# A change to a kernel

A Trainium2 kernel in raw Bass. Each change is traced through the code before it is run; then its result is given, and at the end why.

## The inputs

The reference program's inputs, by name, type and shape:

~~~text
L0_attn_inputs: float32 [4, 1024, 128]
L0_attn_nu_log: float32 [128]
L0_attn_theta_log: float32 [128]
L0_attn_B_re: float32 [128, 128]
L0_attn_B_im: float32 [128, 128]
L0_attn_C_re: float32 [128, 128]
L0_attn_C_im: float32 [128, 128]
L0_attn_D: float32 [128]
L0_attn_gamma_log: float32 [128]
L0_ffn_router_w: float32 [8, 128]
L0_ffn_router_b: float32 [8]
L0_ffn_w1: float32 [8, 1024, 128]
L0_ffn_b1: float32 [8, 1024]
L0_ffn_w2: float32 [8, 128, 512]
L0_ffn_b2: float32 [8, 128]
~~~

## The kernel

This version passes the check below. Parts that the changes do not touch are left out, as marked.

~~~python
from contextlib import ExitStack
from itertools import islice
import concourse.bass as bass
from concourse import mybir
FP32 = mybir.dt.float32
FP16 = mybir.dt.float16
I32 = mybir.dt.int32
ACT = mybir.ActivationFunctionType
ALU = mybir.AluOpType
AX = mybir.AxisListType.X
P = 128
BATCH, SEQ = 4, 1024
TOK = BATCH * SEQ
GT = SEQ // P
NE, HID, TOPK = 8, 512, 2
HB = HID // P
SLOT = 256
NTILE = TOPK * TOK // SLOT + NE - 1
REG = TOK + SLOT
ROWW = P + 2
WS = 16.0
OUTSIDE = 1 << 20
BIG = 3.0e38
# ... lines 24 to 27 left out
EPS = 1e-5
BUFS = 4
LAG = 2
# ... lines 31 to 37 stand in the diff
LATE = BATCH - 1
RANKED, LISTED = 5, 10
HALVES = 2 * BATCH
SEGS = HALVES * NE
WHOLE = [max(0, (TOPK * SEQ // 2 * (h + 1) - NE * (SLOT - 1) + SLOT - 1) // SLOT) for h in range(HALVES - 1)]
# ... lines 43 to 48 stand in the diff
NC = SEQ // CHUNK
CQ = GT // CHUNK
TURNS = SEQ.bit_length() - 1
def macaron_block(nc, x, nu_log, theta_log, b_re, b_im, c_re_t, c_im_t, d_vec, gamma_log,
                  router_t, router_b, w1_t, b1_t, w2_t, b2, out):
    ctx = ExitStack()
    with ctx:
        def sb(name, shape, dt=FP32):
            return ctx.enter_context(nc.sbuf_tensor(name, shape, dt))
        def sem(name):
            return ctx.enter_context(nc.semaphore(name))
# ... lines 60 to 62 left out
        yin = sb("yin", [P, 2, TOPK, GT, P])
        xn = sb("xn", [P, 2, GT, P])
        xnt = sb("xnt", [P, 3, SEQ])
        rows = sb("rows", [P, TOPK, BATCH, GT, ROWW])
# ... lines 67 to 71 left out
        ident = sb("ident", [P, P])
        before = sb("before", [P, P], FP16)
        ones16 = sb("ones16", [P, P], FP16)
        w1h = sb("w1h", [P, NE * 2 * HID], FP16)
# ... lines 76 to 82 stand in the diff
                      for i in range(2)]
        gate_flat, act_flat = [arena[:, 2 * part + i * HB * SLOT:2 * part + (i + 1) * HB * SLOT] for i in range(2)]
        gate, act = [b.rearrange("p (j s) -> p j s", j=HB) for b in (gate_flat, act_flat)]
# ... lines 86 to 107 stand in the diff
        wk = sb("wk", [P, TOPK, GT])
        slotf = sb("slotf", [P, GT, NE])
        slot1 = sb("slot1", [P, TOPK, GT])
        at_slot = sb("at_slot", [P, TOPK, GT, NE])
# ... lines 112 to 123 left out
        tile_row = sb("tile_row", [P, 1])
        entry = sb("entry", [P, NTILE])
        entry_i = sb("entry_i", [SEGS, NTILE], I32)
# ... lines 127 to 135 stand in the diff
        toff_i = sb("toff_i", [SEGS, 2, NTILE], I32)
        tex_i = sb("tex_i", [SEGS, 2, NTILE], I32)
# ... lines 138 to 144 stand in the diff
        padrow = sb("padrow", [P, 2, ROWW])
        meta = sb("meta", [P, METAS, 2, 2])
        meta_i = meta[:, :, :, :].bitcast(I32)
        xt_t = sb("xt_t", [P, STEP, 2, SLOT], FP16)
        yout = sb("yout", [P, OUTS, 2, P])
        b_pow = sb("b_pow", [P, 2, CHUNK, P])
        bt_pow = sb("bt_pow", [P, 2, CHUNK, P])
# ... lines 152 to 166 left out
        def yin_of(f, g):
            if g < 2:
                return yin[:, g, :, :, :]
            if f == 0:
# ... lines 171 to 181 stand in the diff
        up_ps, y_ps, t_ps = bank[0:4], bank[4:6], bank[6:8]
        up_ring = up_ps + [t_ps[1], t_ps[0]]
        rows16 = rows[:, :, :, :, 0:P].bitcast(FP16)
        halves_dram = [r.bitcast(FP16) for r in rows_dram]
# ... lines 186 to 198 stand in the diff
        s_chosen = sem("s_chosen")
        s_btab = sem("s_btab")
# ... lines 201 to 208 left out
        s_lg = sem("s_lg")
        s_dif = sem("s_dif")
        s_edif = sem("s_edif")
        s_oh = sem("s_oh")
        s_rank = sem("s_rank")
        s_slot = sem("s_slot")
        s_sent = [sem(f"s_sent{h}") for h in range(HALVES)]
# ... lines 216 to 221 left out
        s_chain = sem("s_chain")
        s_xt = [sem(f"s_xt{i}") for i in range(STEP)]
        s_meta = [sem(f"s_meta{i}") for i in range(STEP)]
        s_up = [sem(f"s_up{j}") for j in range(HB)]
        s_gate = [sem(f"s_gate{j}") for j in range(HB)]
        s_act = [sem(f"s_act{j}") for j in range(HB)]
# ... lines 228 to 231 left out
        s_landed = sem("s_landed")
        s_done = sem("s_done")
# ... lines 234 to 240 stand in the diff
        s_bt = sem("s_bt")
        s_bu = sem("s_bu")
# ... lines 243 to 252 left out
        number = {inst: n for n, inst in enumerate(order)}
# ... lines 254 to 271 left out
        def up_bank(f, t, j):
            return up_ring[up_turn[f, t, j]]
# ... lines 274 to 279 stand in the diff
        def list_row(n):
            return t_ps[1][0:SEGS, SEGS:SEGS + NTILE] if n == 2 else list_ps[0:SEGS, 0:NTILE]
        def bias_of(n):
            lo, hi = list_of[n]
            at = (t_ps[1] if n == 2 else list_ps)[:, P:P + 2 * HB * (hi - lo)]
            return at.rearrange("p (j t) -> p j t", j=2 * HB)
        list_of = [(0, NTILE), (0, KNOWN), (KNOWN, NTILE)]
        def wait(eng, semaphore, value):
            if not (isinstance(value, int) and value <= 0):
                eng.wait_ge(semaphore, value)
        def expert_tiles(f, tile):
            for t in range(NTILE):
                tile(t, lambda u: f * NTILE + t + u, lambda u, each: each * sent_before(f, t + u))
        block = ctx.enter_context(nc.Block())
# ... lines 294 to 302 stand in the diff
                    sp.dma_start(xres[:, g, ts, :], x[g].rearrange("(p t) d -> p t d", p=P)[:, ts, :])\
                        .then_inc(s_xin[g], 16)
# ... lines 305 to 318 stand in the diff
                    row0 = sp.value_load(pad_i[0:1, f, e:e + 1], min_val=0, max_val=NE * REG - SLOT)
                    sp.dma_start(rows_dram[f][bass.ds(row0, SLOT), :].rearrange("(p r) w -> p r w", r=2),
# ... lines 321 to 324 left out
                def load(t, n, dma):
                    if f > 0 and t == KNOWN:
                        sp.wait_ge(s_tab, 3)
                    row0 = sp.value_load(toff_i[0:1, f, t:t + 1], min_val=0, max_val=NE * REG)
                    for h in range(HALVES):
                        if t == FIRST_OF[h]:
                            sp.wait_ge(s_sent[h], 16 * SENDS * (f + 1))
                    if t == FIRST_OF[HALVES - 1]:
                        sp.wait_ge(s_pad, 16 * (NE + 1) * (f + 1))
                    wait(sp, s_up[HB - 1], n(1 - STEP))
                    sp.dma_start_transpose(xt_t[:, t % STEP, :, :], halves_dram[f][bass.ds(row0, SLOT), 0:2 * P])\
                        .then_inc(s_xt[t % STEP], 16)
                    wait(sp, s_ysent[t % OUTS], 32 * sent_before(f, t + OUTS - METAS, OUTS))
# ... lines 338 to 340 left out
                    if f > 0 and t == KNOWN - NE:
                        sp.wait_ge(s_ends, 1)
# ... lines 343 to 348 left out
                if f == 0:
                    sp.wait_ge(s_turn, 1)
                sp.wait_ge(s_done, f + 1)
                for g in range(BATCH):
                    if g < LATE:
                        tiles = sp.value_load(done_i[0:1, f, g:g + 1], min_val=1, max_val=2 * NTILE)
                        sp.wait_ge(s_landed, tiles)
                    else:
                        sp.wait_ge(s_landed, (f + 1) * NTILE)
                    if g == 2:
                        sp.wait_ge(s_down, (f + 1) * NTILE)
# ... lines 360 to 363 left out
            for g in range(BATCH):
                sp.wait_ge(s_x1, BATCH + g + 1)
                sp.dma_start(out[g].rearrange("(p t) d -> p t d", p=P), xres[:, g, :, :]).then_inc(s_out, 16)
            sp.wait_ge(s_out, 16 * BATCH)
        @block.gpsimd
        def _(pool):
            pool.memset(ident[:, :], 0.0).then_inc(s_pool, 1)
            pool.memset(before[:, :], 1.0).then_inc(s_pool, 1)
            pool.iota(rev_i[:, 0:NE], pattern=[[-1, NE]], base=NE, channel_multiplier=0).then_inc(s_pool, 1)
            pool.iota(rev_i[:, NE:2 * NE], pattern=[[REG, NE]], base=0, channel_multiplier=0).then_inc(s_pool, 1)
            pool.iota(rev_i[:, 2 * NE:], pattern=[[1, 1]], base=0, channel_multiplier=1).then_inc(s_pool, 1)
# ... lines 375 to 381 left out
            pool.memset(ones16[:, :], 1.0).then_inc(s_pool, 1)
# ... lines 383 to 385 left out
            def send_row(f, g, i):
                half, k, t = i // SENDS, i % SENDS // (GT // 2), i // SENDS * (GT // 2) + i % (GT // 2)
# ... lines 388 to 394 stand in the diff
                    out=rows_dram[f], out_offset=bass.IndirectOffsetOnAxis(ap=slot_i[:, k, f, g, t:t + 1], axis=0),
                    in_=rows[:, k, g, t, :], in_offset=None).then_inc(s_sent[2 * g + half], 16)
# ... lines 397 to 430 left out
        def _(act_e):
            def normalise(n):
                kind, f, g = order[n]
                act_e.wait_ge(s_rstd, n + 1)
                if n >= 2:
                    act_e.wait_ge(s_tr, 2 * (n - 1))
                    kind2, f2, g2 = order[n - 2]
                    if kind2 == "ffn":
                        act_e.wait_ge(s_low, f2 * BATCH + g2 + 1)
                for t in range(GT):
                    ins = nc.scalar.activation(xn[:, n % 2, t, :], xres[:, g, t, :], ACT.Identity,
                                               scale=rstd[:, n % 2, t:t + 1], bias=shift[:, n % 2, t:t + 1])
                    if t % 4 == 3:
                        ins.then_inc(s_xn, 1)
            def transposed(n):
                kind, f, g = order[n]
                if kind == "ffn" and f * BATCH + g > 0:
                    act_e.wait_ge(s_logit, f * BATCH + g)
                if kind == "lru" and g >= 2:
                    act_e.wait_ge(s_cx, 2 * (g - 1))
                for c in range(2):
                    act_e.wait_ge(s_tr, 2 * n + c + 1)
                    nc.scalar.copy(xnt[:, xnt_of(n), c * HALF:(c + 1) * HALF], t_ps[c][:, :]).then_inc(s_xnt, 1)
            def high_part(f, g):
                n = number["ffn", f, g]
                act_e.wait_ge(s_xn, 2 * n + 2)
                if f > 0:
                    for half in range(2):
                        act_e.wait_ge(s_sent[2 * g + half], 16 * SENDS)
                nc.scalar.copy(rows16[:, 0, g, :, 0:P], xn[:, n % 2, :, :]).then_inc(s_hi, 1)
# ... lines 461 to 465 left out
                nc.scalar.activation(unused[:, n:n + 1], ones8[:, 0:1], function)
            def second_row(f, g):
# ... lines 468 to 509 stand in the diff
                nc.scalar.copy(bias[:, :, lo:hi], bias_of(n)).then_inc(s_bias, 1)
            def gates(f, t, j, n):
                act_e.wait_ge(s_up[j], n(1))
                nc.scalar.activation(gate[:, j, :], up_bank(f, t, j)[:, 0:SLOT], ACT.Silu, scale=1.0 / WS,
                                     bias=bias[:, j, t:t + 1]).then_inc(s_gate[j], 1)
            def act_high(t, half, n):
                act_e.wait_ge(s_act[2 * half + 1], n(1))
                if half == 0:
                    wait(act_e, s_down, n(1 - BUFS))
                nc.scalar.copy(acth[:, t % BUFS, 2 * half:2 * half + 2, :],
                               act[:, 2 * half:2 * half + 2, :]).then_inc(s_acth[half], 1)
            def weighted(f, t, n, dma):
                act_e.wait_ge(s_meta[t % STEP], dma(STEP, 16))
                wait(act_e, s_ysent[t % OUTS], 32 * sent_before(f, t, OUTS))
                act_e.wait_ge(s_down, n(1))
# ... lines 525 to 528 left out
            def tile(f, t, n, dma):
                if f > 0 and t == KNOWN:
                    act_e.wait_ge(s_bias, 3)
# ... lines 532 to 546 left out
            for f in range(2):
                if f > 0:
                    table_for(ACT.Exp, 2)
                    for i in range(2):
                        act_e.wait_ge(s_btr, i + 1)
                        nc.scalar.copy(bt_pow[:, i, :, :].rearrange("p k d -> p (k d)"), y_ps[i][:, :]).then_inc(s_bt, 1)
                    act_e.wait_ge(s_btr, 3)
                    nc.scalar.copy(k_lag[:, :, :].rearrange("p k d -> p (k d)"), up_ps[3][:, :]).then_inc(s_bt, 1)
# ... lines 555 to 567 left out
                act_e.wait_ge(s_bias, f + 1)
                if f > 0:
                    normalise(number["ffn", 1, LATE])
                act_e.wait_ge(s_tab, f + 1)
# ... lines 572 to 576 left out
        def _(dve):
            count = [0]
            def link(ins):
                count[0] += 1
                ins.then_inc(s_chain, 1)
                dve.wait_ge(s_chain, count[0])
            def linked(ins):
                count[0] += 1
                ins.then_inc(s_chain, 1)
                done = count[0]
                yield
                dve.wait_ge(s_chain, done)
            def together(*chains):
                chains = list(chains)
                while chains:
                    for chain in list(chains):
                        if next(chain, "ended") == "ended":
                            chains.remove(chain)
            V = nc.vector
            def over_e(a):
                return a.unsqueeze(2).to_broadcast([P, GT, NE])
            def over_t(a):
                return a.unsqueeze(1).to_broadcast([P, GT, NE])
# ... lines 600 to 606 stand in the diff
            V.memset(round_up[:, HALVES - 1, :], float(SLOT - 1))
            V.memset(whole[:, 0, :], 0.0)
# ... lines 609 to 614 left out
            for h in range(HALVES):
                V.scalar_tensor_tensor(place[:, h * NE:(h + 1) * NE], rev_f[:, NE:2 * NE], float(NE), rev_f[:, 0:NE],
# ... lines 617 to 632 stand in the diff
                    ins = V.bn_stats(bn[:, t, :], xres[:, g, t, :])
                link(ins)
# ... lines 635 to 637 left out
            def scales(n, count):
# ... lines 639 to 658 left out
            def row_parts(f, g):
                n = number["ffn", f, g]
# ... lines 661 to 690 stand in the diff
                if (f, g) == (1, LATE):
                    yield from exponential(edif[:, q % 2, :], dif[:, q % 2, :], GT)
                else:
                    dve.wait_ge(s_edif, q + 1)
                yield from linked(V.tensor_scalar(den[:, :], edif[:, q % 2, :], 1.0, 2.0 * WS * WS, ALU.add, ALU.mult))
                yield from linked(V.reciprocal(wk[:, 0, :], den[:, :]))
                yield from linked(V.tensor_tensor(wk[:, 1, :], wk[:, 0, :], edif[:, q % 2, :], ALU.mult))
                for k in range(TOPK):
                    ins = V.tensor_copy(rows[:, k, g, :, P + 1:P + 2], wk[:, k, :].unsqueeze(2))
                yield from linked(ins)
            def slots(f, g):
                q = f * BATCH + g
                dve.wait_ge(s_rank, q + 1)
                yield from linked(V.tensor_tensor(slotf[:, :, :],
# ... lines 705 to 711 stand in the diff
                yield from linked(ins)
                for k in range(TOPK):
                    ins = V.tensor_copy(slot_i[:, k, f, g, :], slot1[:, k, :])
                ins.then_inc(s_slot, 1)
            def weights_and_slots(f, g):
                together(row_weights(f, g), slots(f, g))
            def tile_table(n, seqs):
# ... lines 719 to 729 left out
                flat = whole[:, :, :].rearrange("p g e -> p (g e)")
# ... lines 731 to 746 left out
            def tile_list(n, f):
                lo, hi = list_of[n]
                dve.wait_ge(s_listed, n + 1)
                yield from linked(V.tensor_copy(entry_i[:, lo:hi], list_row(n)[:, lo:hi]))
                ins = V.tensor_scalar(tex_i[:, f, lo:hi], entry_i[:, lo:hi], NE - 1, None, ALU.bitwise_and)
                V.tensor_scalar(toff_i[:, f, lo:hi], entry_i[:, lo:hi], NE.bit_length() - 1, None,
                                ALU.logical_shift_right).then_inc(s_tab, 1)
                yield from linked(ins)
                yield from linked(V.tensor_scalar(of_expert[:, lo:hi], tex_i[:, f, lo:hi], expert_at[:, :], None,
                                                  ALU.is_equal))
                V.tensor_tensor(chosen[:, :, lo:hi], of_expert[:, lo:hi].unsqueeze(1).to_broadcast([SEGS, 2 * HB, hi - lo]),
# ... lines 758 to 769 stand in the diff
                yield from linked(V.tensor_scalar(t, src, -87.0, 88.0, ALU.max, ALU.min))
                yield from linked(V.tensor_scalar(k_i, t, LOG2_E, None, ALU.mult))
# ... lines 772 to 787 left out
            angle, turns, half, square, sine, cosine, c_all, s_all = [trig[:, i, :] for i in range(8)]
# ... lines 789 to 926 left out
            def measured(n):
                kind, f, g = order[n]
                dve.wait_ge(s_xin[g], 32)
                for t in range(GT):
                    ins = V.bn_stats(bn[:, t, :], xres[:, g, t, :])
                    if t < GT - 1:
                        yield
                yield from linked(ins)
                for t in range(GT):
                    ins = V.bn_aggr(mv[:, n % 4, t, :], bn[:, t, :])
                    if t < GT - 1:
# ... lines 938 to 972 stand in the diff
                yield 6
                yield from choose(1, LATE)
# ... lines 975 to 988 left out
            def activate(f, t, j, n):
                wait(dve, s_actl[j // 2], n(0))
# ... lines 991 to 993 left out
            def act_low(t, half, n):
                dve.wait_ge(s_acth[half], n(1))
                h2 = slice(2 * half, 2 * half + 2)
                V.tensor_tensor(actl[:, t % BUFS, h2, :], act[:, h2, :], acth[:, t % BUFS, h2, :],
                                ALU.subtract).then_inc(s_actl[half], 1)
            def tile(f, t, n, dma):
# ... lines 1000 to 1014 left out
                activate(f, t, 3, n)
                if f == 0 and t > 0:
# ... lines 1017 to 1024 stand in the diff
                        add_outputs(0, g)
                        statistics(number["lru", 0, g])
# ... lines 1027 to 1031 left out
                    for g in range(BATCH):
                        ffn = number["ffn", 1, g]
# ... lines 1034 to 1057 left out
        def _(pe):
            T = nc.tensor
            def transpose_rows(n):
                for c in range(2):
                    pe.wait_ge(s_xn, 2 * n + c + 1)
                    if n >= 1:
                        pe.wait_ge(s_xnt, 2 * (n - 1) + c + 1)
                    for j in range(4):
                        ins = T.transpose(t_ps[c][:, j * P:(j + 1) * P], xn[:, n % 2, 4 * c + j, :], ident[:, :])
# ... lines 1067 to 1073 stand in the diff
                        pe.wait_ge(s_xnt, 2 * n + (2 if (f, g) == (1, LATE) else 1))
                    if t == GT // 2:
                        pe.wait_ge(s_xnt, 2 * n + 2)
                    ins = T.matmul(logit_bank(f, g)[:, t * NE:(t + 1) * NE], xnt[:, 2, t * P:(t + 1) * P], rwt[:, :],
                                   start=True, stop=True)
                ins.then_inc(s_logit, 1)
            def rank(f, g):
                q = f * BATCH + g
                pe.wait_ge(s_oh, q + 1)
                n = {(0, LATE): 0, (1, LATE - 1): 1, (1, LATE): 2}.get((f, g))
                if n is not None:
                    pe.wait_ge(s_lg, q + 1)
                    T.matmul(count_bank(n)[:, 0:2 * (g + 1) * NE], ones16[:, :],
                             seen[:, f, 1:2 * g + 3, :].rearrange("p g e -> p (g e)"),
                             start=True, stop=True).then_inc(s_cnt, 1)
                if q >= 1:
                    pe.wait_ge(s_slot, q)
                ranks = rank_bank(g)[:, 0:GT * NE].rearrange("p (t e) -> p t e", e=NE)
                T.matmul(ranks, before[:, :], oh[:, q % 2, :, :], start=True, stop=False)
                for t in range(GT - 1):
                    m = GT - 1 - t
                    T.matmul(ranks[:, t + 1:, :], ones16[:, :],
                             oh[:, q % 2, t, :].unsqueeze(1).to_broadcast([P, m, NE]), start=False, stop=False)
                T.matmul(ranks, ones16[:, :], seen[:, f, 2 * g, :].unsqueeze(1).to_broadcast([P, GT, NE]),
                         start=False, stop=True).then_inc(s_rank, 1)
            def tile_row_of(n):
                pe.wait_ge(s_entry, n + 1)
                T.matmul(list_row(n), ones32[:, :], entry[:, :], start=True, stop=True).then_inc(s_listed, 1)
            def bias_rows():
                pe.wait_ge(s_b1u, 1)
                T.transpose(y_ps[0][0:SEGS, 0:P], b1g[:, :, :].rearrange("p e j -> p (e j)"), ident[:, :])\
                    .then_inc(s_b1t, 1)
            def tile_biases(n):
                lo, hi = list_of[n]
# ... lines 1108 to 1110 left out
                T.matmul(bias_of(n), b1t[0:SEGS, :], chosen[:, :, lo:hi], start=True, stop=True).then_inc(s_btab, 1)
# ... lines 1112 to 1114 left out
                             start=True, stop=True)
            pe.wait_ge(s_pool, 9)
# ... lines 1117 to 1129 stand in the diff
                pe.wait_ge(s_bpow, 1)
                pe.wait_ge(s_yout, NTILE)
# ... lines 1132 to 1178 left out
            def up(e_reg, f, t, j):
                for half in range(2):
                    at = pe.snap(e_reg * (2 * HID) + (half * HID + j * P))
                    if half == 0:
                        if up_before[f, t, j] is not None:
                            f_before, t_before, j_before = up_before[f, t, j]
                            pe.wait_ge(s_act[j_before], f_before * NTILE + t_before + 1)
# ... lines 1186 to 1189 left out
                    T.matmul(o, w1h[:, bass.ds(at, P)], xt_t[:, t % STEP, 1, :], start=False, stop=False)
                    ins = T.matmul(o, w1l[:, bass.ds(at, P)], xt_t[:, t % STEP, 0, :], start=False, stop=True)
# ... lines 1192 to 1205 stand in the diff
                    rs = slice(r * P, (r + 1) * P)
                    T.matmul(o, acth[:, t % BUFS, c, rs], w2h[:, bass.ds(at, P)], start=False, stop=False)
# ... lines 1208 to 1212 left out
            for f in range(2):
                b = f * NTILE
                if f > 0:
# ... lines 1216 to 1224 left out
                    for g in range(BATCH):
# ... lines 1226 to 1235 left out
                        if g + 2 < BATCH:
                            transpose_rows(number["lru", 0, g + 2])
# ... lines 1238 to 1245 stand in the diff
                for t in range(NTILE + LAG):
                    if t < NTILE:
# ... lines 1248 to 1300 left out
~~~

## The check

Each version is built for the chip and then run in the instruction-level simulator with its race detector on. The run must end, and the outputs must be finite and agree with the reference within bounds. A version can fail by a data race, a semaphore race, a deadlock, NaN or inf, wrong values, a read of memory that it has not written, or a refusal by the build. The simulator fills memory that was never written with NaN and refuses most reads of bytes that still belong to an earlier tile.

## Change 1, to the kernel above

~~~diff
--- before.py
+++ after.py
@@ -31,7 +31,7 @@
 STEP = 4
 BURSTS = {5: 8, 6: 8}
 METAS, OUTS = 16, 8
-STAGED = 4
+STAGED = 6
 AHEAD_2 = 10
 FIRST_PAUSE, SECOND_PAUSE = 6, 12
 APART = 3
@@ -43,6 +43,7 @@
 FIRST_OF = [0] + WHOLE
 KNOWN = WHOLE[2 * LATE - 1]
 SENDS = TOPK * GT // 2
+NLOW = 32
 NOWHERE = NE * NE * REG + NE - 1
 HALF = SEQ // 2
 CHUNK = 4
@@ -76,7 +77,7 @@
         w1l = sb("w1l", [P, NE * 2 * HID], FP16)
         w2h = sb("w2h", [P, NE * HB * P], FP16)
         w2l = sb("w2l", [P, NE * HB * P], FP16)
-        wst = sb("wst", [P, STAGED, 2 * HID + HB * P])
+        wst = sb("wst", [P, STAGED, 2 * HID])
         arena = wst[:, :, :].rearrange("p i w -> p (i w)")
         part = BUFS * HB * SLOT // 2
         acth, actl = [arena[:, i * part:(i + 1) * part].bitcast(FP16).rearrange("p (i j s) -> p i j s", i=BUFS, j=HB)
@@ -86,22 +87,24 @@
         b1g = sb("b1g", [P, NE, 2 * HB])
         b1t = sb("b1t", [P, P])
         bias = sb("bias", [P, 2 * HB, NTILE])
-        b2p = sb("b2p", [P, NE * P], FP16)
+        b2q = sb("b2q", [P, P], FP16)
+        of_pair = sb("of_pair", [P, NE])
+        pick_e = sb("pick_e", [P, NE, P], FP16)
         rwt = sb("rwt", [P, NE])
         rbb = sb("rbb", [P, NE])
         rev_i = sb("rev_i", [P, 2 * NE + 1], I32)
         rev_f = sb("rev_f", [P, 2 * NE + 1])
         dest_i = sb("dest_i", [P, TOPK, BATCH, GT], I32)
-        lg = sb("lg", [P, GT, NE])
-        m1 = sb("m1", [P, GT])
-        m2 = sb("m2", [P, GT])
-        rr = sb("rr", [P, GT])
-        oh1 = sb("oh1", [P, GT, NE])
-        oh2 = sb("oh2", [P, GT, NE])
-        tmp8 = sb("tmp8", [P, GT, NE])
+        lg = sb("lg", [P, 2, GT, NE])
+        m1 = sb("m1", [P, 2, GT])
+        m2 = sb("m2", [P, 2, GT])
+        rr = sb("rr", [P, 2, GT])
+        oh1 = sb("oh1", [P, 2, GT, NE])
+        oh2 = sb("oh2", [P, 2, GT, NE])
+        tmp8 = sb("tmp8", [P, 2, GT, NE])
         oh = sb("oh", [P, 2, GT, NE], FP16)
         seen = sb("seen", [P, 2, HALVES + 1, NE], FP16)
-        seen1 = sb("seen1", [P, 2, NE])
+        seen1 = sb("seen1", [P, 2, 2, NE])
         dif = sb("dif", [P, 2, GT])
         edif = sb("edif", [P, 2, GT])
         den = sb("den", [P, GT])
@@ -127,9 +130,9 @@
         of_expert = sb("of_expert", [SEGS, NTILE])
         of_block = sb("of_block", [SEGS, 2 * HB])
         expert_at = sb("expert_at", [SEGS, 1])
-        row_i = sb("row_i", [P, 2], I32)
+        row_i = sb("row_i", [P, 3], I32)
+        of_low = sb("of_low", [P, 1])
         of_row = sb("of_row", [SEGS, 1])
-        chosen = sb("chosen", [SEGS, 2 * HB, NTILE])
         ones32 = sb("ones32", [P, SEGS])
         ones8 = sb("ones8", [P, NE])
         unused = sb("unused", [P, 4])
@@ -138,7 +141,6 @@
         pad_i = sb("pad_i", [P, 2, NE], I32)
         needed_i = sb("needed_i", [P, LATE, NE], I32)
         needed = sb("needed", [P, LATE, NE])
-        lacks = sb("lacks", [P, LATE, HALVES - 1, NE], FP16)
         lacking = sb("lacking", [P, LATE, HALVES - 1])
         done = sb("done", [P, LATE])
         done_i = sb("done_i", [P, 2, LATE], I32)
@@ -171,11 +173,22 @@
                 half = arena[:, (g - 2) * TOPK * SEQ:(g - 1) * TOPK * SEQ]
                 return half.rearrange("p (k t d) -> p k t d", k=TOPK, t=GT)
             return xn[:, :, :, :] if g == 2 else xnt[:, 0:2, :].rearrange("p k (t d) -> p k t d", t=GT)
-        b2b = yin[0:2, 0, :, :, :].rearrange("p k t d -> p k (t d)")
-        b2h = yin[0:2, 1, :, :, :].rearrange("p k t d -> p k (t d)").bitcast(FP16)
+        w2st = yin[:, :, :, :, :].rearrange("p i k t d -> p (i k t d)")
+        def w1st(e):
+            if e < STAGED:
+                return wst[:, e, :]
+            flat = yout[:, :, :, :].rearrange("p i r d -> p (i r d)")
+            return flat[:, (e - STAGED) * 2 * HID:(e - STAGED + 1) * 2 * HID]
         rot = [gate_flat[:, i * NC:(i + 1) * NC] for i in range(4)]
         yre, yim = [act_flat[:, i * NC:(i + 1) * NC] for i in range(2)]
+        picks = pick_e[:, :, :].rearrange("p e d -> p (e d)")
         yin_flat = yin[:, :, :, :, :].rearrange("p i k t d -> p (i k t d)")
+        b2s = bt_pow[:, 1, 0, :]
+        b2m = bt_pow[:, 1, 1, :].bitcast(FP16)[:, 0:P]
+        lacks = bt_pow[:, 1, 2:4, :].rearrange("p k d -> p (k d)")[:, 0:LATE * (HALVES - 1) * NE]\
+            .rearrange("p (g h e) -> p g h e", g=LATE, h=HALVES - 1)
+        chosen = bt_pow[0:SEGS, 0, :, :].rearrange("p k d -> p (k d)")[:, 0:2 * HB * NTILE]\
+            .rearrange("p (j t) -> p j t", j=2 * HB)
         scaled = [yin_flat[:, i * P:(i + 1) * P] for i in range(2 * (2 * CHUNK - 1))]
         turned = [yin_flat[:, (i + 8) * NC:(i + 9) * NC] for i in range(2)]
         bank = [ctx.enter_context(nc.psum_tensor(f"bank{i}", [P, 512], FP32)) for i in range(8)]
@@ -186,13 +199,18 @@
         logit_ps, rank_ps, count_ps, list_ps = bank[2], bank[3], bank[0], bank[1]
         s_xin = [sem(f"s_xin{g}") for g in range(BATCH)]
         s_small = sem("s_small")
-        s_w = [sem(f"s_w{i}") for i in range(STAGED)]
+        s_w1 = [sem(f"s_w1_{e}") for e in range(NE)]
+        s_w2 = sem("s_w2")
+        s_pick = sem("s_pick")
+        s_picked = sem("s_picked")
         s_route = sem("s_route")
         s_pool = sem("s_pool")
         s_b2 = sem("s_b2")
         s_ones = sem("s_ones")
-        s_wh = sem("s_wh")
-        s_wl = sem("s_wl")
+        s_w1h = sem("s_w1h")
+        s_w1l = sem("s_w1l")
+        s_w2h = sem("s_w2h")
+        s_w2l = sem("s_w2l")
         s_b1u = sem("s_b1u")
         s_b1t = sem("s_b1t")
         s_b1c = sem("s_b1c")
@@ -234,7 +252,7 @@
         s_ysent = [sem(f"s_ysent{i}") for i in range(OUTS)]
         s_yin = [[sem(f"s_yin{g}_{k}") for k in range(TOPK)] for g in range(BATCH)]
         s_x1 = sem("s_x1")
-        s_row = sem("s_row")
+        s_row = [[sem(f"s_row{g}_{h}") for h in range(2)] for g in range(BATCH)]
         s_bpow = sem("s_bpow")
         s_turn = sem("s_turn")
         s_btr = sem("s_btr")
@@ -274,6 +292,8 @@
         def rank_bank(g):
             return t_ps[0] if g == LATE else rank_ps
         def logit_bank(f, g):
+            if f == 0 and g % 2 == 1:
+                return y_ps[1]
             return t_ps[1] if (f, g) == (1, LATE) else logit_ps
         def count_bank(n):
             return t_ps[1] if n == 2 else count_ps
@@ -294,9 +314,12 @@
         @block.sync
         def _(sp):
             route = [(rwt[:, :], router_t), (rbb[:, :], router_b.partition_broadcast(P))]
-            small = [(b1g[:, :, :], b1_t), (b2b[:, 0, :], b2.partition_broadcast(2)),
+            small = [(b1g[:, :, :], b1_t), (b2s[0:NE, :], b2.rearrange("(e d) -> e d", e=NE)),
+                     (b2s[NLOW:NLOW + NE, :], b2.rearrange("(e d) -> e d", e=NE)),
                      (b_pow[:, 0, 0, :], b_re), (b_pow[:, 1, 0, :], b_im), (c_pow[:, 0, 0, :], c_re_t), (c_pow[:, 1, 0, :], c_im_t),
                      (vec[:, 0:1], nu_log), (vec[:, 1:2], theta_log), (vec[:, 3:4], d_vec), (vec[:, 2:3], gamma_log)]
+            def load_w1(e):
+                sp.dma_start(w1st(e), w1_t[:, e, :]).then_inc(s_w1[e], 16)
             for g in range(BATCH):
                 for c in range(2):
                     ts = slice(c * GT // 2, (c + 1) * GT // 2)
@@ -305,14 +328,15 @@
                 if g == 0:
                     for dst, src in route:
                         sp.dma_start(dst, src).then_inc(s_route, 16)
-            for e in range(NE):
-                if e == STAGED:
-                    for dst, src in small:
-                        sp.dma_start(dst, src).then_inc(s_small, 16)
-                if e >= STAGED:
-                    sp.wait_ge(s_wl, 2 * (e - STAGED + 1))
-                sp.dma_start(wst[:, e % STAGED, 0:2 * HID], w1_t[:, e, :]).then_inc(s_w[e % STAGED], 16)
-                sp.dma_start(wst[:, e % STAGED, 2 * HID:], w2_t[:, e, :]).then_inc(s_w[e % STAGED], 16)
+                if 1 <= g < LATE:
+                    load_w1(g - 1)
+            for e in range(2, NE):
+                load_w1(e)
+            for dst, src in small:
+                sp.dma_start(dst, src).then_inc(s_small, 16)
+            for i in range(NE // 2):
+                sp.dma_start(w2st[:, i * 2 * HB * P:(i + 1) * 2 * HB * P].rearrange("p (e w) -> p e w", e=2),
+                             w2_t[:, 2 * i:2 * i + 2, :]).then_inc(s_w2, 16)
             for f in range(2):
                 sp.wait_ge(s_tab, f + 1)
                 def pad(e):
@@ -388,7 +412,7 @@
                 if i == 0:
                     pool.wait_ge(s_slot, f * BATCH + g + 1)
                 if k == 1 and t % (GT // 2) == 0:
-                    pool.wait_ge(s_row, 2 * (f * BATCH + g) + half + 1)
+                    pool.wait_ge(s_row[g][half], 16 * (f + 1))
                 if i in (FIRST_PAUSE, SECOND_PAUSE) and g + 1 < (BATCH if f == 0 else LATE):
                     pool.wait_ge(s_logit if i == FIRST_PAUSE else s_rank, f * BATCH + g + 2)
                 pool.indirect_dma_start(
@@ -468,42 +492,49 @@
                 act_e.wait_ge(s_low, f * BATCH + g + 1)
                 for half in range(2):
                     ts = slice(half * GT // 2, (half + 1) * GT // 2)
-                    nc.scalar.copy(rows16[:, 1, g, ts, :], rows16[:, 0, g, ts, :]).then_inc(s_row, 1)
+                    act_e.dma_start(rows16[:, 1, g, ts, :], rows16[:, 0, g, ts, :]).then_inc(s_row[g][half], 16)
             def exp_dif(f, g):
                 q = f * BATCH + g
                 act_e.wait_ge(s_dif, q + 1)
                 nc.scalar.activation(edif[:, q % 2, :], dif[:, q % 2, :], ACT.Exp).then_inc(s_edif, 1)
             def weight_high(e):
-                act_e.wait_ge(s_w[e % STAGED], 32 * (e // STAGED + 1))
-                nc.scalar.mul(w1h[:, e * 2 * HID:(e + 1) * 2 * HID], wst[:, e % STAGED, 0:2 * HID], WS).then_inc(s_wh, 1)
-                nc.scalar.mul(w2h[:, e * HB * P:(e + 1) * HB * P], wst[:, e % STAGED, 2 * HID:], WS).then_inc(s_wh, 1)
+                act_e.wait_ge(s_w1[e], 16)
+                nc.scalar.mul(w1h[:, e * 2 * HID:(e + 1) * 2 * HID], w1st(e), WS).then_inc(s_w1h, 1)
+            def second_high(i):
+                if i == 0:
+                    act_e.wait_ge(s_w2, 16 * (NE // 2))
+                at = slice(i * 2 * HB * P, (i + 1) * 2 * HB * P)
+                nc.scalar.mul(w2h[:, at], w2st[:, at], WS).then_inc(s_w2h, 1)
             act_e.wait_ge(s_ones, 1)
             table_for(ACT.Exp, 0)
-            def second_bias():
-                act_e.wait_ge(s_small, 16 * 10)
-                nc.scalar.mul(b2b[:, 1, :], b2b[:, 0, :], WS * WS).then_inc(s_b2, 1)
-                act_e.wait_ge(s_b2, 1)
-                nc.scalar.copy(b2h[:, 0, 0:NE * P], b2b[:, 1, :]).then_inc(s_b2, 1)
-                act_e.wait_ge(s_b2, 2)
-                nc.scalar.mul(b2h[:, 1, 0:NE * P], b2h[:, 0, 0:NE * P], ident[0:2, 0:1]).then_inc(s_b2, 1)
+            act_e.wait_ge(s_pick, 1)
+            nc.scalar.copy(pick_e[:, :, :], of_pair[:, :].unsqueeze(2).to_broadcast([P, NE, P])).then_inc(s_picked, 1)
+            weight_high(0)
             rows_of(0, 0)
-            for g in range(BATCH):
-                if g + 1 < BATCH:
-                    normalise(number["ffn", 0, g + 1])
-                    high_part(0, g + 1)
-                    if g > 0:
-                        weight_high(g - 1)
-                    transposed(number["ffn", 0, g + 1])
-                else:
-                    second_bias()
-                    for e in range(BATCH - 2, NE - 3):
-                        weight_high(e)
-                exp_dif(0, g)
-                second_row(0, g)
+            for g in range(1, BATCH):
+                normalise(number["ffn", 0, g])
+                if g < LATE:
+                    high_part(0, g)
+                transposed(number["ffn", 0, g])
+                if g == 1:
+                    exp_dif(0, 0)
+                if g < LATE:
+                    second_row(0, g - 1)
+                    weight_high(2 * g - 1)
+                    weight_high(2 * g)
+            high_part(0, LATE)
+            weight_high(5)
+            exp_dif(0, 1)
+            exp_dif(0, 2)
+            second_row(0, 2)
             act_e.wait_ge(s_b1t, 1)
             nc.scalar.copy(b1t[0:SEGS, :], y_ps[0][0:SEGS, 0:P]).then_inc(s_b1c, 1)
-            for e in range(NE - 3, NE):
+            for e in range(6, NE):
                 weight_high(e)
+            exp_dif(0, LATE)
+            for i in range(NE // 2):
+                second_high(i)
+            second_row(0, LATE)
             def list_biases(n):
                 lo, hi = list_of[n]
                 act_e.wait_ge(s_btab, n + 1)
@@ -600,7 +631,7 @@
             V.memset(ones8[:, :], 1.0).then_inc(s_ones, 1)
             V.memset(seen[:, :, 0, :], 0.0)
             link(V.memset(padrow[:, :, :], 0.0))
-            link(V.memset(b2p[:, :], 0.0))
+            V.memset(b2q[:, :], 0.0)
             link(V.memset(padrow[:, :, P:P + 1].bitcast(I32), OUTSIDE))
             V.memset(ones32[:, :], 1.0)
             V.memset(round_up[:, 0:HALVES - 1, :], 0.0)
@@ -617,16 +648,19 @@
                                        ALU.mult, ALU.subtract)
             V.tensor_scalar(tile_row[:, :], rev_f[:, 2 * NE:], float(NE * SLOT), float(NE), ALU.mult, ALU.add)
             V.tensor_scalar(row_i[:, 0:1], rev_i[:, 2 * NE:], NE.bit_length() - 1, None, ALU.logical_shift_right)
+            V.tensor_scalar(row_i[:, 2:3], rev_i[:, 2 * NE:], NLOW - 1, None, ALU.bitwise_and)
             link(V.tensor_scalar(row_i[:, 1:2], rev_i[:, 2 * NE:], NE - 1, None, ALU.bitwise_and))
+            V.tensor_copy(of_low[:, :], row_i[:, 2:3])
             V.tensor_copy(expert_at[:, :], row_i[0:SEGS, 0:1])
             V.tensor_copy(of_row[:, :], row_i[0:SEGS, 1:2])
-            V.tensor_scalar(of_block[:, :], rev_f[0:SEGS, 0:NE], -1.0, float(NE), ALU.mult, ALU.add)
-            for k in range(TOPK):
-                for g in range(BATCH):
-                    ins = V.tensor_copy(rows[:, k, g, :, P:P + 1].bitcast(I32),
-                                        dest_i[:, k, g, :].unsqueeze(2))
-            link(ins)
-            link(V.tensor_scalar(of_block[:, :], of_block[:, :], of_row[:, :], None, ALU.is_equal))
+            link(V.tensor_scalar(of_pair[:, :], rev_f[:, 0:NE], -1.0, float(NE), ALU.mult, ALU.add))
+            link(V.tensor_scalar(of_block[:, :], of_pair[0:SEGS, :], of_row[:, :], None, ALU.is_equal))
+            V.tensor_scalar(of_pair[:, :], of_pair[:, :], of_low[:, :], None, ALU.is_equal).then_inc(s_pick, 1)
+            def destinations():
+                for k in range(TOPK):
+                    for g in range(BATCH):
+                        V.tensor_copy(rows[:, k, g, :, P:P + 1].bitcast(I32), dest_i[:, k, g, :].unsqueeze(2))
+                        yield
             def measure(n):
                 kind, f, g = order[n]
                 for t in range(GT):
@@ -661,30 +695,34 @@
                 dve.wait_ge(s_hi, f * BATCH + g + 1)
                 V.tensor_tensor(rows16[:, 0, g, :, P:2 * P], xn[:, n % 2, :, :], rows16[:, 0, g, :, 0:P],
                                 ALU.subtract).then_inc(s_low, 1)
-            def pick(o, m):
-                yield from linked(V.tensor_reduce(m[:, :], lg[:, :, :], AX, ALU.max))
-                yield from linked(V.tensor_tensor(tmp8[:, :, :], lg[:, :, :], over_e(m[:, :]), ALU.is_ge))
-                yield from linked(V.tensor_tensor(tmp8[:, :, :], tmp8[:, :, :], over_t(rev_f[:, 0:NE]), ALU.mult))
-                yield from linked(V.tensor_reduce(rr[:, :], tmp8[:, :, :], AX, ALU.max))
-                yield from linked(V.tensor_tensor(o[:, :, :], tmp8[:, :, :], over_e(rr[:, :]), ALU.is_equal))
+            def pick(o, m, i):
+                yield from linked(V.tensor_reduce(m[:, i, :], lg[:, i, :, :], AX, ALU.max))
+                yield from linked(V.tensor_tensor(tmp8[:, i, :, :], lg[:, i, :, :], over_e(m[:, i, :]), ALU.is_ge))
+                yield from linked(V.tensor_tensor(tmp8[:, i, :, :], tmp8[:, i, :, :], over_t(rev_f[:, 0:NE]), ALU.mult))
+                yield from linked(V.tensor_reduce(rr[:, i, :], tmp8[:, i, :, :], AX, ALU.max))
+                yield from linked(V.tensor_tensor(o[:, i, :, :], tmp8[:, i, :, :], over_e(rr[:, i, :]), ALU.is_equal))
             def choose(f, g):
                 q = f * BATCH + g
+                i = q % 2
                 dve.wait_ge(s_logit, q + 1)
-                yield from linked(V.tensor_tensor(lg[:, :, :], logit_bank(f, g)[:, 0:GT * NE].rearrange("p (t e) -> p t e", e=NE),
+                yield from linked(V.tensor_tensor(lg[:, i, :, :], logit_bank(f, g)[:, 0:GT * NE].rearrange("p (t e) -> p t e", e=NE),
                                      over_t(rbb[:, :]), ALU.add))
-                yield from pick(oh1, m1)
-                yield from linked(V.scalar_tensor_tensor(lg[:, :, :].rearrange("p t e -> p (t e)"),
-                                            oh1[:, :, :].rearrange("p t e -> p (t e)"), -BIG,
-                                            lg[:, :, :].rearrange("p t e -> p (t e)"), ALU.mult, ALU.add))
-                yield from pick(oh2, m2)
-                V.tensor_tensor(dif[:, q % 2, :], m2[:, :], m1[:, :], ALU.subtract).then_inc(s_dif, 1)
-                V.tensor_tensor(oh[:, q % 2, :, :], oh1[:, :, :], oh2[:, :, :], ALU.add).then_inc(s_oh, 1)
+                yield from pick(oh1, m1, i)
+                yield from linked(V.scalar_tensor_tensor(lg[:, i, :, :].rearrange("p t e -> p (t e)"),
+                                            oh1[:, i, :, :].rearrange("p t e -> p (t e)"), -BIG,
+                                            lg[:, i, :, :].rearrange("p t e -> p (t e)"), ALU.mult, ALU.add))
+                yield from pick(oh2, m2, i)
+                V.tensor_tensor(dif[:, i, :], m2[:, i, :], m1[:, i, :], ALU.subtract).then_inc(s_dif, 1)
+                V.tensor_tensor(oh[:, i, :, :], oh1[:, i, :, :], oh2[:, i, :, :], ALU.add).then_inc(s_oh, 1)
+                yield
                 dve.wait_ge(s_oh, q + 1)
                 for half in range(2):
-                    ins = V.tensor_reduce(seen1[:, half, :],
-                                          oh[:, q % 2, 0:(half + 1) * GT // 2, :].rearrange("p t e -> p e t"), AX, ALU.add)
+                    ins = V.tensor_reduce(seen1[:, i, half, :],
+                                          oh[:, i, 0:(half + 1) * GT // 2, :].rearrange("p t e -> p e t"), AX, ALU.add)
                 yield from linked(ins)
-                V.tensor_tensor(seen[:, f, 2 * g + 1:2 * g + 3, :], seen1[:, :, :],
+                if g > 0:
+                    dve.wait_ge(s_lg, q)
+                V.tensor_tensor(seen[:, f, 2 * g + 1:2 * g + 3, :], seen1[:, i, :, :],
                                 seen[:, f, 2 * g, :].unsqueeze(1).to_broadcast([P, 2, NE]), ALU.add).then_inc(s_lg, 1)
             def row_weights(f, g):
                 q = f * BATCH + g
@@ -705,7 +743,7 @@
                                                   rank_bank(g)[:, 0:GT * NE].rearrange("p (t e) -> p t e", e=NE),
                                                   over_t(rev_f[:, NE:2 * NE]), ALU.add))
                 for k, o in enumerate((oh1, oh2)):
-                    ins = V.tensor_tensor(at_slot[:, k, :, :], slotf[:, :, :], o[:, :, :], ALU.mult)
+                    ins = V.tensor_tensor(at_slot[:, k, :, :], slotf[:, :, :], o[:, q % 2, :, :], ALU.mult)
                 yield from linked(ins)
                 for k in range(TOPK):
                     ins = V.tensor_reduce(slot1[:, k, :], at_slot[:, k, :, :], AX, ALU.add)
@@ -758,12 +796,20 @@
                                 of_block[:, :].unsqueeze(2).to_broadcast([SEGS, 2 * HB, hi - lo]), ALU.mult)\
                     .then_inc(s_chosen, 1)
             def weight_low(e):
-                for i, (hi, lo, a, b) in enumerate(((w1h, w1l, 0, 2 * HID), (w2h, w2l, 2 * HID, 2 * HID + HB * P))):
-                    w = b - a
-                    dve.wait_ge(s_wh, 2 * e + i + 1)
-                    wait(dve, s_wl, 2 * e + i)
-                    V.scalar_tensor_tensor(lo[:, e * w:(e + 1) * w], wst[:, e % STAGED, a:b], WS, hi[:, e * w:(e + 1) * w],
-                                           ALU.mult, ALU.subtract).then_inc(s_wl, 1)
+                dve.wait_ge(s_w1h, e + 1)
+                wait(dve, s_w1l, e)
+                at = slice(e * 2 * HID, (e + 1) * 2 * HID)
+                V.scalar_tensor_tensor(w1l[:, at], w1st(e), WS, w1h[:, at], ALU.mult, ALU.subtract).then_inc(s_w1l, 1)
+            def second_low(i):
+                dve.wait_ge(s_w2h, i + 1)
+                wait(dve, s_w2l, i)
+                at = slice(i * 2 * HB * P, (i + 1) * 2 * HB * P)
+                V.scalar_tensor_tensor(w2l[:, at], w2st[:, at], WS, w2h[:, at], ALU.mult, ALU.subtract).then_inc(s_w2l, 1)
+            def second_bias():
+                V.tensor_scalar(b2q[0:NE, :], b2s[0:NE, :], WS * WS, None, ALU.mult)
+                link(V.tensor_scalar(b2m[NLOW:NLOW + NE, :], b2s[NLOW:NLOW + NE, :], WS * WS, None, ALU.mult))
+                V.scalar_tensor_tensor(b2q[NLOW:NLOW + NE, :], b2s[NLOW:NLOW + NE, :], WS * WS, b2m[NLOW:NLOW + NE, :],
+                                       ALU.mult, ALU.subtract).then_inc(s_b2, 1)
             def exponential(dst, src, w):
                 t, k, acc = [ex[:, i, 0:w] for i in range(3)]
                 k_i, two_k = [ex_i[:, i, 0:w] for i in range(2)]
@@ -938,35 +984,34 @@
                         yield
                 yield from linked(ins)
             together(measured(0))
-            together(scales(0, 1))
-            together(measured(1))
+            together(scales(0, 1), measured(1), destinations())
             together(scales(1, 1), measured(2))
+            together(measured(3))
+            row_parts(0, 0)
             dve.wait_ge(s_route, 16 * 2)
-            row_parts(0, 0)
-            together(measured(3))
             together(choose(0, 0), scales(2, 1))
-            weights_and_slots(0, 0)
+            together(row_weights(0, 0), slots(0, 0), scales(3, 1))
             row_parts(0, 1)
-            together(choose(0, 1), scales(3, 1))
-            weights_and_slots(0, 1)
             weight_low(0)
+            weight_low(1)
+            weight_low(2)
             row_parts(0, 2)
-            together(choose(0, 2))
-            weight_low(1)
-            dve.wait_ge(s_small, 16 * 10)
+            dve.wait_ge(s_small, 16 * 11)
             V.tensor_scalar(b1g[:, :, HB:2 * HB], b1g[:, :, HB:2 * HB], WS, None, ALU.mult).then_inc(s_b1u, 1)
-            weights_and_slots(0, 2)
+            together(choose(0, 1), choose(0, 2))
+            weight_low(3)
+            weight_low(4)
+            together(row_weights(0, 1), slots(0, 1), choose(0, 3))
+            together(tile_table(0, BATCH), row_weights(0, 2), slots(0, 2))
+            weight_low(5)
+            together(tile_list(0, 0))
+            weight_low(6)
+            weight_low(7)
             row_parts(0, 3)
-            together(choose(0, 3))
-            together(tile_table(0, BATCH))
-            weight_low(2)
-            together(tile_list(0, 0))
-            dve.wait_ge(s_b2, 3)
-            link(V.tensor_tensor(b2b[:, 0, :], b2b[:, 1, :], b2h[:, 0, 0:NE * P], ALU.subtract))
-            V.scalar_tensor_tensor(b2p[0:2, :], b2b[:, 0, :], ident[0:2, 1:2], b2h[:, 1, 0:NE * P],
-                                   ALU.mult, ALU.add).then_inc(s_b2, 1)
-            for e in range(3, NE):
-                weight_low(e)
+            together(row_weights(0, LATE), slots(0, LATE))
+            second_bias()
+            for i in range(NE // 2):
+                second_low(i)
             tables, late = recurrence_tables(), None
             def late_sequence():
                 row_parts(1, LATE)
@@ -1017,8 +1062,6 @@
                     background(tables, 4)
                 if f > 0 and t > 2:
                     background(late, 8)
-                if f == 0 and t == 0:
-                    weights_and_slots(0, LATE)
             for f in range(2):
                 if f > 0:
                     for g in range(2):
@@ -1067,7 +1110,9 @@
                     ins.then_inc(s_tr, 1)
             def logits(f, g):
                 n, q = number["ffn", f, g], f * BATCH + g
-                if q >= 1:
+                if f == 0:
+                    wait(pe, s_oh, q - 1)
+                else:
                     pe.wait_ge(s_oh, q)
                 for t in range(GT):
                     if t == 0:
@@ -1117,13 +1162,18 @@
             idle_products(26)
             transpose_rows(0)
             pe.wait_ge(s_route, 16 * 2)
-            for g in range(BATCH):
-                logits(0, g)
-                if g + 1 < BATCH:
-                    transpose_rows(g + 1)
-                rank(0, g)
-                if g == 2:
-                    bias_rows()
+            logits(0, 0)
+            transpose_rows(1)
+            rank(0, 0)
+            logits(0, 1)
+            transpose_rows(2)
+            logits(0, 2)
+            transpose_rows(3)
+            rank(0, 1)
+            bias_rows()
+            logits(0, 3)
+            rank(0, 2)
+            rank(0, 3)
             tile_row_of(0)
             tile_biases(0)
             def lru_matrices():
@@ -1192,14 +1242,16 @@
                 ins.then_inc(s_up[j], 1)
             def down(e_reg, t, c, n):
                 if c == 0:
+                    if t == 0:
+                        pe.wait_ge(s_w2l, NE // 2)
+                        pe.wait_ge(s_b2, 1)
                     wait(pe, s_yout, n(-1))
                 if c % 2 == 0:
                     pe.wait_ge(s_actl[c // 2], n(1))
                 if c == 0:
                     bias_at = pe.snap(e_reg * P)
-                    for r in range(2):
-                        T.matmul(y_ps[t % 2][:, r * P:(r + 1) * P], ones16[:, :], b2p[:, bass.ds(bias_at, P)],
-                                 start=(r == 0), stop=False)
+                    T.matmul(y_ps[t % 2][:, 0:2 * P].rearrange("p (r d) -> p r d", r=2), picks[0:2 * NLOW, bass.ds(bias_at, P)],
+                             b2q[0:2 * NLOW, :].unsqueeze(1).to_broadcast([2 * NLOW, 2, P]), start=True, stop=False)
                 at = pe.snap(e_reg * (HB * P) + c * P)
                 for r in range(2):
                     o = y_ps[t % 2][:, r * P:(r + 1) * P]
@@ -1238,8 +1290,8 @@
                     tile_row_of(1)
                     tile_biases(1)
                 else:
-                    pe.wait_ge(s_wl, 2 * NE)
-                    pe.wait_ge(s_b2, 4)
+                    pe.wait_ge(s_w1l, NE)
+                    pe.wait_ge(s_picked, 1)
                 pe.wait_ge(s_tab, f + 1)
                 pe.wait_ge(s_bias, f + 1)
                 expert = {0: expert_of(f, 0)}
~~~

### Trace

1. Hunks in order.
 - Constants: `STAGED` 4→6, new `NLOW` = 32. `wst` becomes [P,6,1024]. `b2p` is replaced by `b2q`, `of_pair`, `pick_e`. The routing scratch (`lg`, `m1`, `oh1`, ...) gets a parity index.
 - Small tables: `row_i` widens, `of_low` is new. `chosen`, `lacks`, `b2s`, `b2m` become views of `bt_pow`. `w2st` is all of `yin`, and `w1st(6..7)` is `yout`.
 - Semaphores: `s_w1[e]`, `s_w2`, `s_pick`, `s_picked`, `s_w1h/l`, `s_w2h/l`, and `s_row[g][h]` counted in 16s.
 - Banks: `logit_bank` is `y_ps[1]` for f=0 with odd g.
 - SP loads are reordered. The pool wait moves to `s_row[g][half]`. ACT's second row becomes a DMA, and ACT's startup is reordered.
 - DVE: `of_pair`, `destinations`, parity in `choose`/`slots`, split weight lows, new `second_bias`, new startup order.
 - PE: new `logits` wait, new startup order, one bias matmul in `down`.

2. Sizes. `wst`: 6*1024 = 6144 words, as 4*1536 = 6144 before, so acth 0:2048, actl 2048:4096, gate to 5120 and act to 6144 still fit. `w2st` is 2*2*8*128 = 4096 = NE*HB*P. `yout` is 8*2*128 = 2048 words, two experts of 1024. NTILE = 32+7 = 39, so `chosen` needs 8*39 = 312 ≤ 512. `lacks` needs 3*7*8 = 168 ≤ 256. SBUF change in bytes: b2q/pick_e/of_pair +2336, b2p −2048, scratch about +1192, chosen −1248, lacks −336: about −100. Sixteen semaphores are added; the full count is not printed. No space fault follows.

3. Do the `bt_pow` views collide? `chosen` is [:,0], `b2s` [:,1,0], `b2m` [:,1,1], `lacks` [:,1,2:4]: disjoint. ACT fills `bt_pow` only for f=1 after `s_btr`. In f=1, `tile_list(1)` writes `chosen` after `s_listed` ≥ 2, raised by `tile_row_of(1)`. That matmul is issued after the whole PE sequence loop, and the Trainium skill's TensorE page says matmuls complete in program order. That closes `chosen`. The lines that write `lacks` and the `bt_pow` matmuls are left out, so its timing stays open without evidence of a fault.

4. Second bias. `of_pair` = -(NE-e)+NE = e, linked; `of_block` reads it, linked; then it becomes (p&31 == e). ACT waits `s_pick` and copies it to `pick_e`. Of partitions 0-63, 0-7 and 32-39 select, the rest are 0. `b2q` is memset over all P, then rows 0:8 get fp16(256*b2) and rows 32:40 get 256*b2 − `b2m`. `b2m` is linked before its read, and both SBUF inputs start at partition 32, one quadrant. Small DMAs: 1+2+4+4 = 11, matching `16 * 11`. The matmul has K=64 and N=256, start=True over all 256 columns; the `down` products then add with start=False. `down` at t=0 waits `s_b2` 1 and `s_w2l` 4, and `s_picked` is waited before. The value is high plus low, as before.

5. Weights. SP issues w1 for 0, 1, then 2..7: each once, on its own semaphore. ACT highs: 0; 1,2; 3,4; 5; 6,7, in order, so `s_w1h` ≥ e+1 names the right expert. The w2 DMAs are four, total 64 = 16*(NE//2), waited in full. Arena and yout are overwritten only after PE passed `s_w1l` ≥ 8. `yin` is reused by DVE tables after `second_low`, whose waits on `s_w2h` cover ACT's reads.

6. Second row by DMA. `act_e.wait_ge(s_low, ...)` follows `s_hi`, so both source parts have completed before issue. Pool waits 16*(f+1) on a semaphore with one DMA per pass. In f=1, `high_part` waits both `s_sent` halves at 16*8; these include k=1 sends, which waited the earlier DMA. Reading and writing are ordered. The destination is 512 contiguous bytes per row and leaves columns P and P+1 alone.

7. Routing hazards. `logits(0,2)` waits `s_oh` ≥ 1, covering `choose(0,0)`'s read of bank 2; `logits(0,3)` waits ≥ 2, covering `choose(0,1)`'s read of bank 5. `logits(0,1)` writes a fresh bank. Is bank 5 disturbed by `bias_rows`? It writes `y_ps[0]`, bank 4. The paired `choose(0,1), choose(0,2)` use parities 1 and 0. `seen[2]` is ordered by `s_lg` ≥ 1, and `seen[4]` by `s_lg` ≥ 2, whose increment is emitted first in the last round. No DVE self-wait precedes its increment.

8. Does `choose(0,3)` destroy parity 1 while `slots(0,1)` reads it? `slots` reads `o[:, 1]` in round 2 and waits for the link in round 3; `choose` writes `oh1[:,1]` in round 6. `oh[:,1]` comes later still, after `slots(0,1)` waited `s_rank` ≥ 2. `dif[:,1]` is rewritten after `row_weights(0,1)` waited `s_edif` ≥ 2. `edif[:,1]` is rewritten by ACT after `s_dif` ≥ 4, long after its round-3 read. All close.

9. Deadlock in the startup. ACT g=1: `transposed(1)` needs `s_logit` 1, and `exp_dif(0,0)` needs `s_dif` 1. g=2: `s_low` ≥ 1, `s_logit` ≥ 2, then `second_row(0,1)` needs `s_low` 2, from DVE after `slots(0,0)`, which needs `rank(0,0)`, placed on PE before `logits(0,1)`. g=3: rstd 4 comes from `scales(3)`, emitted alongside `slots(0,0)`. DVE then needs highs 0-2, `s_hi` 3, logits 2 and 3, highs 3 and 4: all emitted by ACT, or for the logits by PE, without a later DVE step. `exp_dif(0,1)` comes right after `weight_high(5)`.

10. PE tail: `rank(0,1)` needs `s_slot` 1; `bias_rows` needs `s_b1u`, issued before `choose(0,1)`; `rank(0,2)` needs `s_slot` 2; the count matmul of `rank(0,3)` runs before its wait on `s_slot` 3, so `tile_table(0)` can start, and `slots(0,2)` in the same `together` supplies 3. `rank(0,3)` writes bank 6 after `logits(0,3)` waited `s_xnt` 8. `row_parts(0,3)` needs `s_hi` 4, given before ACT's wait on `s_b1t`. ACT's last `second_row` waits `s_low` 4, from that `row_parts`. No cycle.

11. `destinations()` lost its link, but only the pool reads those columns, after a later DVE increment of `s_slot`; the skill's PSUM page gives VectorE a strict FIFO queue. The extra bare `yield` in `choose` shifts the late sequence by one background step; the drain lines (1000-1014) are left out, so a small uncertainty remains. The scratch of `tile_table`, now interleaved with `slots(0,2)`, is likewise left out.

12. Weighing: no printed line yields a fault. The riskiest new accesses are the `bt_pow` overlays, where `dve.wait_ge(s_listed, n + 1)` closes `chosen`, and the parity-1 reuse, closed by `slots`' link in round 3. The unseen `lacks` timing for f=1 is the main residual, and it would show as a data race. The forecast is a pass.

Verdict before the run: it passes the check (chance of passing: 77 in 100).

### Result

The version passed the check.

## Why change 1 passed

A near version failed with a data race:

~~~text
RaceCondition: Single-core race (core 0)
WRITE(of_pair) without proper synchronization with prior op READ(of_pair) which is DVE instruction #31, but this WRITE is only synchronized with DVE instructions through #30.
Prior Instruction I-4857 : DVE TensorScalarPtr wait:S[s_chain]>=5 out=[dt.float32@of_block_set:[[8, 64], [1, 8]]] in=[dt.float32@of_pair_set:[[8, 64], [1, 8]], dt.float32@of_row_set:[[1, 64], [1, 1]]] op0=AluOpType.is_equal reverse0=False op1=AluOpType.bypass reverse1=False apply_transpose=False is_tensor_scalar_addr=False is_scalar_tensor_tensor=False is_tensor_tensor_scan=False negate_second_output=False 
[cut]
~~~

From that version to this one:

~~~diff
--- before.py
+++ after.py
@@ -655,5 +655,5 @@
             V.tensor_copy(of_row[:, :], row_i[0:SEGS, 1:2])
             link(V.tensor_scalar(of_pair[:, :], rev_f[:, 0:NE], -1.0, float(NE), ALU.mult, ALU.add))
-            V.tensor_scalar(of_block[:, :], of_pair[0:SEGS, :], of_row[:, :], None, ALU.is_equal)
+            link(V.tensor_scalar(of_block[:, :], of_pair[0:SEGS, :], of_row[:, :], None, ALU.is_equal))
             V.tensor_scalar(of_pair[:, :], of_pair[:, :], of_low[:, :], None, ALU.is_equal).then_inc(s_pick, 1)
             def destinations():
~~~

The place that could most easily have broken is the in-place rewrite of `of_pair`. The change first fills it with block numbers. `of_block` is then computed from `of_pair[0:SEGS, :]`, and the next DVE instruction overwrites all of `of_pair` with `is_equal` against `of_low`. That is a write after a read on one engine.

The line that keeps it right is `link(V.tensor_scalar(of_block[:, :], of_pair[0:SEGS, :], of_row[:, :], None, ALU.is_equal))`. `link` increments `s_chain` and makes DVE wait for that count before the rewrite is issued.

The near version had the same instruction without `link`. Its message names the pair: the read of `of_pair` by `TensorScalarPtr` with `out=[dt.float32@of_block_set...]` is DVE instruction #31, while the write is synchronized only through #30. The rule, that a same-engine rewrite on DVE must be synchronized with the earlier reader, comes from the message. The skill page on VectorE measures stale data for a read after a write with no semaphore and does not measure this write-after-read order.

The kernel before the change had no `of_pair`; it computed `of_block` in place. Its first step had no `link` of its own but was covered by the `link(ins)` on a later DVE copy, and its second step was itself linked.

On a chip. No chip run of this version is shown, and a pass in the simulator leaves that open.

The trace in hindsight. The forecast was right. Step 4 decided the real risk only in part: "`of_pair` = -(NE-e)+NE = e, linked; `of_block` reads it, linked; then it becomes (p&31 == e)" records both links but never names the overwrite as a hazard, and step 12 ranked the `bt_pow` overlays and the parity-1 reuse as riskiest instead.

The recounted 39 tiles, 312 and 168 words, 11 small DMAs and 4096 words of w2 agree with the code.

Steps 3 and 11 rested on left-out lines: the `lacks` timing for f=1, the scratch of `tile_table`, and the drain lines behind the bare `yield`. The pass settles these for the simulator only.

To carry over. When a change reuses one buffer for two successive values on the Vector engine, check that every reader of the first value, even the instruction just before, is covered by a wait or an explicit drain before the in-place rewrite.
